# A change to a kernel

A Trainium2 kernel in raw Bass. Each change is traced through the code before it is run; then its result is given, and at the end why.

## The inputs

The reference program's inputs, by name, type and shape:

~~~text
x: float32 [8, 128, 256]
ctx_2048: float32 [8, 128, 256]
L0_attn_in_proj_w: float32 [768, 256]
L0_attn_dt_proj_w: float32 [256, 128]
L0_attn_dt_proj_b: float32 [256]
L0_attn_A_log: float32 [256, 32]
L0_attn_D_param: float32 [256]
L0_attn_out_proj_w: float32 [256, 256]
L0_attn_gate_w: float32 [704, 256]
L0_attn_up_w: float32 [704, 256]
L0_attn_down_w: float32 [256, 704]
L0_attn_norm1_w: float32 [256]
L0_attn_norm2_w: float32 [256]
L0_xattn_theta_w: float32 [64, 128]
L0_xattn_theta_b: float32 [64]
L0_xattn_phi_w: float32 [64, 128]
L0_xattn_phi_b: float32 [64]
L0_xattn_g_w: float32 [64, 128]
L0_xattn_g_b: float32 [64]
L0_xattn_ln_gamma: float32 [64, 256]
L0_xattn_ln_beta: float32 [64, 256]
L0_xattn_out_w: float32 [128, 64]
L0_xattn_out_b: float32 [128]
L0_ffn_gate_w: float32 [256, 8]
L0_ffn_gate_b: float32 [8]
L0_ffn_expert_w: float32 [8, 256, 256]
L0_ffn_expert_b: float32 [8, 256]
L1_attn_Wq: float32 [256, 256]
L1_attn_Wk: float32 [256, 256]
L1_attn_Wv: float32 [256, 256]
L1_attn_Wo: float32 [256, 256]
L1_xattn_decay: float32 []
L1_xattn_W_in: float32 [256, 256]
L1_xattn_b_in: float32 [256]
L1_xattn_W_out: float32 [256, 256]
L1_xattn_b_out: float32 [256]
L1_xattn_gamma: float32 [256]
L1_xattn_beta: float32 [256]
L1_ffn_W1: float32 [7, 256, 256]
L1_ffn_Wg: float32 [7, 256, 256]
L1_ffn_W2: float32 [7, 256, 256]
L1_ffn_Ws1: float32 [256, 256]
L1_ffn_Wsg: float32 [256, 256]
L1_ffn_Ws2: float32 [256, 256]
L1_ffn_gate_w: float32 [256, 7]
L1_ffn_gate_b: float32 [7]
L1_ffn_biases: float32 [7]
L2_attn_W_qkv: float32 [256, 768]
L2_attn_W_o: float32 [256, 256]
L2_xattn_ln_w: float32 [256]
L2_xattn_ln_b: float32 [256]
L2_xattn_wq: float32 [2048, 256]
L2_xattn_wq_scale: float32 []
L2_xattn_q_in_scale: float32 [256]
L2_xattn_wqx: float32 [2048, 256]
L2_xattn_wqx_scale: float32 []
L2_xattn_qx_in_scale: float32 [256]
L2_xattn_wk: float32 [1024, 256]
L2_xattn_wk_scale: float32 []
L2_xattn_k_in_scale: float32 [256]
L2_xattn_wv: float32 [1024, 256]
L2_xattn_wv_scale: float32 []
L2_xattn_v_in_scale: float32 [256]
L2_xattn_w_kv_x: float32 [2048, 256]
L2_xattn_qln_w: float32 [128]
L2_xattn_qln_b: float32 [128]
L2_xattn_kln_w: float32 [128]
L2_xattn_kln_b: float32 [128]
L2_xattn_qxln_w: float32 [128]
L2_xattn_qxln_b: float32 [128]
L2_xattn_kxln_w: float32 [128]
L2_xattn_kxln_b: float32 [128]
L2_xattn_wproj: float32 [256, 4096]
L2_xattn_proj_w_scale: float32 []
L2_xattn_proj_in_scale: float32 []
L2_xattn_proj_smooth: float32 [4096]
L2_ffn_W_up: float32 [1024, 256]
L2_ffn_b_up: float32 [1024]
L2_ffn_W_down: float32 [128, 1024]
L2_ffn_b_down: float32 [128]
L2_ffn_W_q: float32 [1024, 128]
L2_ffn_keys: float32 [8, 45, 2, 64]
L2_ffn_down_embed: float32 [2048, 128]
L2_ffn_up_embed: float32 [2048, 256]
L3_attn_Wq: float32 [256, 256]
L3_attn_bq: float32 [256]
L3_attn_Wk: float32 [64, 256]
L3_attn_bk: float32 [64]
L3_attn_Wv: float32 [64, 256]
L3_attn_bv: float32 [64]
L3_attn_Wo: float32 [256, 256]
L3_attn_bo: float32 [256]
L3_xattn_Wq: float32 [256, 256]
L3_xattn_Wg: float32 [256, 256]
L3_xattn_bg: float32 [256]
L3_xattn_Wkv: float32 [512, 256]
L3_xattn_Wo: float32 [256, 256]
L3_ffn_ln1_w: float32 [256]
L3_ffn_ln2_w: float32 [256]
L3_ffn_Wq: float32 [256, 256]
L3_ffn_Wk: float32 [256, 256]
L3_ffn_Wv: float32 [256, 256]
L3_ffn_Wo: float32 [256, 256]
L3_ffn_A: float32 [256, 16]
L3_ffn_B: float32 [16, 1024]
L3_ffn_W_in_base: float32 [1024, 256]
L3_ffn_W_up_base: float32 [1024, 256]
L3_ffn_W_down: float32 [256, 1024]
~~~

## The kernel

This version passes the check below. Parts that the changes do not touch are left out, as marked.

~~~python
from contextlib import ExitStack
import numpy as np
import concourse.bass as bass
from concourse import mybir
ACT = mybir.ActivationFunctionType
ALU = mybir.AluOpType
AX = mybir.AxisListType
F32 = mybir.dt.float32
BF16 = mybir.dt.bfloat16
I32 = mybir.dt.int32
U16 = mybir.dt.uint16
ds = bass.ds
# ... lines 13 to 101 left out
def build_program(nc, dram, out_d):
# ... lines 103 to 190 left out
    with stack:
        sbuf = stack.enter_context(nc.sbuf_tensor('sbuf', [128, 53100], F32))
        psum = stack.enter_context(nc.psum_tensor('psum', [128, 4096], F32))
        def view(memory, start, shape, dtype=F32):
            n = 1
            for d in shape:
                n *= d
            words = n if dtype in (F32, I32) else n // 2
            v = memory[:, start:start + words]
            if dtype is not F32:
                v = v.bitcast(dtype)
            if len(shape) > 1:
                names = 'abcd'[:len(shape)]
                v = v.rearrange(f"p ({' '.join(names)}) -> p {' '.join(names)}", **dict(zip(names, shape)))
            return v
        ident = view(sbuf, 0, [128])
# ... lines 207 to 226 left out
        st0 = view(sbuf, 43976, [64])
        u0 = view(sbuf, 44040, [256])
        un0 = view(sbuf, 44296, [256])
        unT0 = view(sbuf, 44552, [2, 128])
# ... lines 231 to 503 left out
        L2x_uT = view(psum, 3840, [2, 128])
# ... lines 505 to 530 left out
        cand = view(sbuf, 46408, [8, 8, 8])
        t8_p = [view(sbuf, 46920 + 64 * p, [8, 8]) for p in range(2)]
        q8_p = [view(sbuf, 47048 + 8 * p, [8]) for p in range(2)]
        d8 = view(sbuf, 47064, [8])
        top8s = view(sbuf, 47072, [2, 8, 8])
        zps = view(psum, 3072, [1024])
# ... lines 537 to 542 stand in the diff
        def L2f_pool_items(g):
            return sum(L2f_by_pool(i) for i in range(g))
        def L2f_dve_items(g):
            return g - L2f_pool_items(g)
        w_qg3 = view(sbuf, 7424, [2, 512])
        w_kv3 = view(sbuf, 8448, [2, 512])
# ... lines 549 to 637 left out
        L0x_start = {'bn': 8, 'stats': 8, 'lnvar': 4, 'rstd': 4, 'u': 8, 'xr': 4, 'max': 4, 'sub': 4, 'exp': 4, 'norm': 8, 'pT': 4, 'pTc': 4,
                     'cat': 3, 'sq': 8, 'sum': 4, 'ln': 4, 'factor': 2, 'prod': 12, 'bias': 4, 'silu': 12, 'proj': 8, 'resid': 4, 'const': 4}
        L1x_start = {'decay': 64, 'bn': 16, 'stats': 16, 'lnvar': 6, 'rstd': 6, 'ysum': 32, 'prod': 16, 'xr': 8, 'resid': 12}
        L2a_start = {'const': 8, 'factor': 6, 'bn': 32, 'stats': 32, 'lnvar': 12, 'rstd': 12, 'u': 16, 'uT': 4, 'unT': 4, 'qTc': 1, 'kTc': 4, 'v': 4,
                     'vc': 4, 'score': 4, 'prod': 24, 'max': 8, 'sub': 8, 'exp': 8, 'pT': 8, 'pTc': 8, 'o': 4, 'recip': 4, 'norm': 12, 'proj': 12,
                     'resid': 20}
        L2x_start = {'scaled': 2, 'sums': 4, 'centred': 5, 'bn': 38, 'stats': 38, 'ln': 8, 'factor': 7, 'u': 22, 'uT': 10, 'unT': 10, 'ratio': 4,
# ... lines 645 to 656 stand in the diff
                     'qTc': 81, 'kTc': 84, 'score': 116, 'mask': 129, 'max': 128, 'exp': 136, 'recip': 92, 'prob': 68, 'pT': 120, 'pTc': 120,
                     'o': 92, 'cat': 79, 'proj': 108, 'resid': 60, 'sub': 64, 'ur': 8, 'xr': 16, 'mod': 4, 'low': 4, 't': 4, 'gate': 20, 'up': 20,
                     'silu': 144, 'prod': 136}
        L0a_later_loaded = stack.enter_context(nc.semaphore('L0a_later_loaded'))
        L0a_stack_loaded = [stack.enter_context(nc.semaphore(f'L0a_stack{s}_loaded')) for s in range(4)]
        L0a_crep_loaded = [stack.enter_context(nc.semaphore(f'L0a_crep{p}_loaded')) for p in range(4)]
        bn_done = stack.enter_context(nc.semaphore('bn_done'))
        stats_done = stack.enter_context(nc.semaphore('stats_done'))
        lnvar_done = stack.enter_context(nc.semaphore('lnvar_done'))
        rstd_done = stack.enter_context(nc.semaphore('rstd_done'))
        u_done = stack.enter_context(nc.semaphore('u_done'))
        ur_done = stack.enter_context(nc.semaphore('ur_done'))
        uT_done = stack.enter_context(nc.semaphore('uT_done'))
        unT_done = stack.enter_context(nc.semaphore('unT_done'))
# ... lines 671 to 683 left out
        exp_done = stack.enter_context(nc.semaphore('exp_done'))
# ... lines 685 to 689 left out
        centred_done = stack.enter_context(nc.semaphore('centred_done'))
# ... lines 691 to 706 left out
        factor_done = stack.enter_context(nc.semaphore('factor_done'))
# ... lines 708 to 715 left out
        resid_done = stack.enter_context(nc.semaphore('resid_done'))
# ... lines 717 to 752 left out
        prep_done = stack.enter_context(nc.semaphore('prep_done'))
# ... lines 754 to 767 left out
        shift_done = stack.enter_context(nc.semaphore('shift_done'))
        simexp_done = stack.enter_context(nc.semaphore('simexp_done'))
        cand_done = stack.enter_context(nc.semaphore('cand_done'))
# ... lines 771 to 811 left out
        def _(sp):
# ... lines 813 to 844 left out
            sp.dma_start(b_g[:, :], b_g_d.to_broadcast([128, 64])).then_inc(L0x_w_loaded, 16)
# ... lines 846 to 1258 left out
        def _(act):
# ... lines 1260 to 1483 left out
            for b in range(4):
# ... lines 1485 to 1494 left out
                act.activation(st1[:, 9:10], st1[:, 8:9], ACT.Exp, scale=-0.5).then_inc(L1a_scalar_done, 1)
# ... lines 1496 to 1505 left out
                act.activation(unT0[:, 0:2, :], ps0[:, 0, 0:256], ACT.Copy).then_inc(L1a_scalar_done, 1)
                act.wait_ge(L1a_matmul_done, 12*b + 14)
                act.activation(unT1[:, 0:2, :], ps1[:, 0, 0:256], ACT.Copy).then_inc(L1a_scalar_done, 1)
            def L1x_rstd(a, b, c):
                act.wait_ge(stats_done, L1x_start['stats'] + b)
                act.activation(L1x_lnv[:, a:b], L1x_mv[:, a:b, 1], ACT.Ln, bias=eps5[:, 0:1]).then_inc(lnvar_done, 1)
                act.wait_ge(lnvar_done, L1x_start['lnvar'] + c)
                act.activation(L1x_r[:, a:b], L1x_lnv[:, a:b], ACT.Exp, scale=-0.5).then_inc(rstd_done, 1)
# ... lines 1514 to 1523 left out
            act.activation(st0[:, 9:10], st0[:, 8:9], ACT.Exp, scale=-0.5).then_inc(L1f_scalar_done, 1)
            act.wait_ge(L1f_scalar_done, 14)
            act.activation(st1[:, 9:10], st1[:, 8:9], ACT.Exp, scale=-0.5).then_inc(L1f_scalar_done, 1)
# ... lines 1527 to 1531 left out
            for b in range(4):
# ... lines 1533 to 1545 left out
                act.activation(pr1_0[:, :], lg1_0[:, :], ACT.Exp, accum_out=st0[:, 17:18]).then_inc(L1f_scalar_done, 1)
                act.activation(pr1_1[:, :], lg1_1[:, :], ACT.Exp, accum_out=st1[:, 17:18]).then_inc(L1f_scalar_done, 1)
# ... lines 1548 to 1550 left out
                act.activation(st0[:, 9:10], st0[:, 8:9], ACT.Exp, scale=-0.5).then_inc(L1f_scalar_done, 1)
                act.wait_ge(L1f_scalar_done, 23*b + 25)
                act.activation(st1[:, 9:10], st1[:, 8:9], ACT.Exp, scale=-0.5).then_inc(L1f_scalar_done, 1)
# ... lines 1554 to 1588 left out
                act.activation(unT0[:, 0:2, :], ps0[:, 0, 0:256], ACT.Copy).then_inc(L1f_scalar_done, 1)
                act.wait_ge(L1f_matmul_done, 34*b + 31)
                act.activation(unT1[:, 0:2, :], ps1[:, 0, 0:256], ACT.Copy).then_inc(L1f_scalar_done, 1)
            def L2x_factor(n):
                act.wait_ge(stats_done, L2x_start['stats'] + n + 1)
                act.activation(st0[:, 8:9], st0[:, 7:8], ACT.Ln, scale=1.0 + 1e-5, bias=eps2[:, 0:1]).then_inc(ln_done, 1)
                act.wait_ge(ln_done, L2x_start['ln'] + n + 1)
                act.activation(st0[:, 9:10], st0[:, 8:9], ACT.Exp, scale=-0.5).then_inc(factor_done, 1)
            def L2x_unT(n):
                act.wait_ge(uT_done, L2x_start['uT'] + n + 1)
                if n > 0:
                    act.wait_ge(ratio_done, L2x_start['ratio'] + 4 * n)
                for c in range(2):
                    last = act.activation(unT0[:, c, :], (L2x_uT_first if n == 0 else L2x_uT)[:, c, :], ACT.Identity, scale=lnb2[:, 0, c:c + 1], bias=lnb2[:, 1, c:c + 1])
                last.then_inc(unT_done, 1)
# ... lines 1604 to 1609 left out
            def L2a_rstd(a, b, c):
                act.wait_ge(stats_done, L2a_start['stats'] + b - 2)
                act.activation(L2a_lnv[:, a:b], L2a_mv[:, a:b, 1], ACT.Ln, bias=eps5[:, 0:1]).then_inc(lnvar_done, 1)
                act.wait_ge(lnvar_done, L2a_start['lnvar'] + c)
                act.activation(L2a_r[:, a:b], L2a_lnv[:, a:b], ACT.Exp, scale=-0.5).then_inc(rstd_done, 1)
            def L2a_unTc(n):
                act.wait_ge(uT_done, L2a_start['uT'] + n - 1)
                act.activation(L2a_unT[:, :, :], L2a_front[:, 0:256], ACT.Copy).then_inc(unT_done, 1)
            def L2a_qTc(n):
                act.wait_ge(k_done, n + 1)
                if n > 0:
                    act.wait_ge(score_done, L2a_start['score'] + n)
# ... lines 1622 to 1629 left out
            def L2a_exp(n, a):
                act.wait_ge(sub_done, L2a_start['sub'] + 2 * n + a + 1)
                act.activation(L2a_P[a][:, :, :], L2a_P[a][:, :, :], ACT.Exp, scale=0.25).then_inc(exp_done, 1)
# ... lines 1633 to 1664 left out
                    act.wait_ge(L2x_w_loaded, 96)
                    L2x_unT(0)
            def L2f_rstd(n):
                if n > 1:
                    act.preload_act_table_set('natural_log_exp_and_others')
                act.wait_ge(stats_done, L2f_start['stats'] + 2 * n + 2)
# ... lines 1671 to 1676 stand in the diff
                    act.wait_ge(ratio_done, L2x_start['ratio'] + 32)
                act.activation(unT0[:, 0:2, :], L2x_uT[:, :, :] if n == 0 else pro[:, 0:256].rearrange('p (c s) -> p c s', c=2), ACT.Copy).then_inc(unT_done, 1)
            def L2f_he(n, a, b):
                act.wait_ge(up_done, L2f_start['up'] + n + 1)
                for j in range(a, b):
                    last = act.activation(he[:, j, :], pro[:, 128 * j:128 * j + 128], ACT.Silu, bias=b_u2[:, j:j + 1])
                if b == 8:
                    last.then_inc(he_done, 1)
            def L2x_squares(i):
                act.wait_ge(q_done, L2x_start['q'] + i + 1)
                if i > 0:
# ... lines 1688 to 1696 left out
            def L2x_rstd(i):
# ... lines 1698 to 1702 left out
                act.activation(rstd[:, :], lnvar[:, :], ACT.Exp, scale=-0.5).then_inc(rstd_done, 1)
            def L2x_qkT(i):
                part = i // 4 % 2
                act.wait_ge(qT_done, i + 1)
                if i > 0:
                    act.wait_ge(score_done, L2x_start['score'] + i)
                act.activation(qT2[:, :, :], L2x_qT[:, :, :], ACT.Identity, scale=nw2[:, part, 0:1], bias=nw2[:, part, 1:2]).then_inc(qTc_done, 1)
                act.wait_ge(kT_done, i + 1)
                act.activation(kT2[:, :, :], L2x_kT[:, :, :], ACT.Identity, scale=nws[:, part, 0:1], bias=nws[:, part, 1:2]).then_inc(kTc_done, 1)
            def L2x_exp(i):
# ... lines 1713 to 1715 left out
                for h in range(4):
                    last = act.activation(prob[:, h, :], L2x_s[:, h, :], ACT.Exp, bias=smax[:, h:h + 1], accum_out=esum[:, h:h + 1])
                last.then_inc(exp_done, 1)
# ... lines 1719 to 1754 left out
            def L2f_h2T(n):
                act.wait_ge(down_done, L2f_start['down'] + n + 1)
                act.activation(h2T_p[n % 2][:, :], pro[:, 0:128], ACT.Identity, bias=b_d2[:, 0:1]).then_inc(h2T_done, 1)
            def L2f_qc(n):
                act.wait_ge(q_done, L2f_start['q'] + n + 1)
                act.activation(qc[:, :, :], pro[:, :], ACT.Copy).then_inc(qc_done, 1)
            def L2f_simc(n):
                act.wait_ge(score_done, L2f_start['score'] + n + 1)
                act.activation(sim_p[n % 2][:, :, :, :], pro.rearrange('p (q c) -> p q c', q=2)[:, :, 0:360].rearrange('p q (h k) -> p q h k', h=8), ACT.Copy).then_inc(simc_done, 1)
# ... lines 1764 to 1770 stand in the diff
                act.wait_ge(stats_done, L3a_start['stats'] + n + 1)
                act.activation(st0[:, 8:9], st0[:, 7:8], ACT.Ln, bias=eps5[:, 0:1]).then_inc(lnvar_done, 1)
                act.wait_ge(lnvar_done, L3a_start['lnvar'] + n + 1)
                act.activation(st0[:, 9:10], st0[:, 8:9], ACT.Exp, scale=-0.5).then_inc(rstd_done, 1)
            def L3a_unT(n):
                act.wait_ge(uT_done, L3a_start['uT'] + n + 1)
                act.activation(unT0[:, 0:2, :], L3a_front[:, 0:256], ACT.Copy).then_inc(unT_done, 1)
            def L3a_qTc(n):
                act.wait_ge(q_done, L3a_start['q'] + n + 1)
                if n > 1:
                    act.wait_ge(score_done, L3a_start['score'] + 4 * n - 4)
                for c in range(2):
                    last = act.activation(L3a_qT[n % 2][:, c, :], L3a_front[:, 128 * c:128 * c + 128], ACT.Identity, bias=b_q3[:, c:c + 1])
# ... lines 1784 to 1805 left out
            for n in range(8):
                for s in range(16):
# ... lines 1808 to 1822 left out
                    if n < 7:
# ... lines 1824 to 1826 left out
                            L2f_h2T(n + 1)
                        if s == 5:
                            L2f_qc(n + 1)
                        if s == 6:
                            L2f_simc(n + 1)
                        if s == 10:
# ... lines 1833 to 1838 stand in the diff
            L2f_gt(7, 1)
            def L3a_exp(p):
                act.wait_ge(sub_done, L3a_start['sub'] + p + 1)
                act.activation(L3a_P[p % 2][:, :, :], L3a_P[p % 2][:, :, :], ACT.Exp, scale=0.3535533905932738).then_inc(exp_done, 1)
            def L3a_pTc(p):
                act.wait_ge(pT_done, L3a_start['pT'] + p + 1)
# ... lines 1845 to 1859 left out
            def L3x_rstd(n):
# ... lines 1861 to 1863 left out
                act.activation(L3x_st[:, n, 9:10], L3x_st[:, n, 8:9], ACT.Exp, scale=-0.5).then_inc(L3x_rstd_done, 1)
            def L3x_unTc(n):
                act.wait_ge(L3x_uT_done, n + 1)
                if n > 1:
                    act.wait_ge(gate_done, L3x_start['gate'] + n - 1)
                act.activation(L3x_unT[n % 2][:, :, :], L3x_uTp[:, :], ACT.Copy).then_inc(L3x_unT_done, 1)
            def L3x_kexp(n):
                act.wait_ge(clip_done, L3x_start['clip'] + n + 1)
                act.activation(L3x_km[n % 2][:, :], L3x_km[n % 2][:, :], ACT.Exp).then_inc(expo_done, 1)
            def L3x_vcopy(n):
                act.wait_ge(clip_done, L3x_start['clip'] + n + 1)
                if n > 1:
                    act.wait_ge(summary_done, L3x_start['summary'] + n - 1)
                act.activation(L3x_v[n % 2][:, :, 0:128], L3x_C[:, 256:512].rearrange('p (c e) -> p c e', c=2), ACT.Copy).then_inc(vc_done, 1)
            def L3x_qexp(n):
                act.wait_ge(oclip_done, L3x_start['oclip'] + n + 1)
                act.activation(L3x_qm[n % 2][:, :], L3x_qm[n % 2][:, :], ACT.Exp).then_inc(oexpo_done, 1)
            def L3x_gexp(n):
                act.wait_ge(prep_done, L3x_start['prep'] + n + 1)
                act.activation(L3x_e[n % 2][:, :, :], L3x_g[n % 2][:, :, :], ACT.Exp).then_inc(exp_done, 1)
            def L3x_gln(n):
                act.wait_ge(exp_done, L3x_start['exp'] + n + 1)
                act.activation(L3x_e[n % 2][:, :, :], L3x_e[n % 2][:, :, :], ACT.Ln, bias=one[:, 0:1]).then_inc(ln_done, 1)
            def L3x_dln(n):
                act.wait_ge(oq_done, L3x_start['oq'] + n + 1)
                act.activation(L3x_r[n % 2][:, :, :], L3x_ND[n % 2][:, 256:512], ACT.Ln, bias=eps6[:, 0:1]).then_inc(ratio_done, 1)
            def L3x_rexp(n):
                act.wait_ge(sum_done, L3x_start['sum'] + n + 1)
                act.activation(L3x_r[n % 2][:, :, :], L3x_r[n % 2][:, :, :], ACT.Exp, scale=-1.0).then_inc(factor_done, 1)
# ... lines 1893 to 1922 left out
            def L3f_rstd(a, b, c):
                act.wait_ge(stats_done, L3f_start['stats'] + b)
# ... lines 1925 to 1927 left out
                act.activation(L3f_st[:, a:b, 10:12], L3f_st[:, a:b, 8:10], ACT.Exp, scale=-0.5).then_inc(rstd_done, 1)
            def L3f_unT(n):
                act.wait_ge(uT_done, L3f_start['uT'] + n + 1)
# ... lines 1931 to 1934 left out
                last.then_inc(unT_done, 1)
            def L3f_qTc(n):
                act.wait_ge(q_done, L3f_start['q'] + n + 1)
                if n > 0:
                    act.wait_ge(score_done, L3f_start['score'] + n)
# ... lines 1940 to 1947 left out
            def L3f_exp(n, a):
                act.wait_ge(sub_done, L3f_start['sub'] + 2 * n + a + 1)
                act.activation(L3f_P[a][:, :, :], L3f_P[a][:, :, :], ACT.Exp, scale=0.25).then_inc(exp_done, 1)
# ... lines 1951 to 1963 left out
            def L3f_silu(n, h):
                act.wait_ge(gate_done, L3f_start['gate'] + 2 * n + h + 1)
# ... lines 1966 to 2024 left out
        def _(dve):
            dve.wait_ge(x_loaded, 16)
            def L0a_stats(a, b):
                for n in range(a, b):
                    dve.bn_stats(L0a_bn[:, n, :], x[:, n, :]).then_inc(bn_done, 1)
                for n in range(a, b):
                    dve.wait_ge(bn_done, n + 1)
                    dve.bn_aggr(L0a_mv[:, n, :], L0a_bn[:, n, :]).then_inc(stats_done, 1)
# ... lines 2033 to 2611 left out
            def L2a_stats(a, b):
                for n in range(a, b):
                    dve.bn_stats(L2a_bn[:, n, :], x[:, n, :]).then_inc(bn_done, 1)
                for n in range(a, b):
                    dve.wait_ge(bn_done, L2a_start['bn'] + n - 1)
                    dve.bn_aggr(L2a_mv[:, n, :], L2a_bn[:, n, :]).then_inc(stats_done, 1)
            def L2a_keys(n):
                dve.wait_ge(qTc_done, L2a_start['qTc'] + n + 1)
                if n > 0:
                    dve.wait_ge(score_done, L2a_start['score'] + n)
                dve.tensor_tensor(L2a_kM[:, :, :, :], L2a_front[:, 256:512].rearrange('p (c s) -> p c s', c=2).unsqueeze(2).to_broadcast([128, 2, 2, 128]), L2a_mask2[:, None, :].unsqueeze(3).to_broadcast([128, 2, 2, 128]), ALU.mult).then_inc(kTc_done, 1)
            def L2a_bias(n, a):
                dve.wait_ge(score_done, L2a_start['score'] + n + 1)
                if n == 0 and a == 1:
                    dve.wait_ge(centred_done, L2x_start['centred'] + 8)
# ... lines 2627 to 2641 left out
            def L2a_resid(n):
                dve.wait_ge(proj_done, L2a_start['proj'] + n + 1)
                dve.tensor_tensor(x[:, n, :], L2a_out[:, :], x[:, n, :], ALU.add).then_inc(resid_done, 1)
# ... lines 2645 to 2654 left out
            dve.wait_ge(factor_done, L2a_start['factor'] + 1)
# ... lines 2656 to 2686 left out
            dve.wait_ge(resid_done, L2a_start['resid'] + 8)
            def L2f_stats(n):
                if n > 0:
                    dve.wait_ge(u_done, L2f_start['u'] + n)
                dve.bn_stats(st0[:, 0:6], x[:, n, :]).then_inc(stats_done, 1)
                dve.wait_ge(stats_done, L2f_start['stats'] + 2 * n + 1)
                dve.bn_aggr(st0[:, 6:8], st0[:, 0:6]).then_inc(stats_done, 1)
            def L2f_u(n):
                dve.wait_ge(factor_done, L2f_start['factor'] + n + 1)
                if n > 0:
                    dve.wait_ge(uT_done, L2f_start['uT'] + n)
                else:
                    dve.wait_ge(uT_done, L2x_start['uT'] + 8)
                dve.tensor_scalar(u0[:, :], x[:, n, :], st0[:, 6:7], st0[:, 9:10], ALU.subtract, ALU.mult).then_inc(u_done, 1)
# ... lines 2701 to 2703 left out
            def L2x_norm(i):
# ... lines 2705 to 2707 left out
                dve.tensor_tensor(qk[:, 0:4, :], L2x_q[:, :, :], rstd[:, 0:4].unsqueeze(2).to_broadcast([128, 4, 128]), ALU.mult)
                dve.tensor_tensor(qk[:, 4:6, :], L2x_k[:, :, :], rstd[:, 4:6].unsqueeze(2).to_broadcast([128, 2, 128]), ALU.mult).then_inc(norm_done, 1)
            def L2x_max(i):
                dve.wait_ge(score_done, L2x_start['score'] + i + 1)
                dve.tensor_reduce(smax[:, :], L2x_s[:, :, :], AX.X, ALU.max, negate=True).then_inc(max_done, 1)
            def L2x_recip(i):
                dve.wait_ge(exp_done, L2x_start['exp'] + i + 1)
# ... lines 2715 to 2717 left out
            def L2x_smooth(i):
                c = 4 * (i % 8)
                dve.wait_ge(o_done, L2x_start['o'] + i + 1)
                dve.tensor_tensor(ratio[:, :, :], L2x_o[:, :, :], smr[:, c:c + 4].unsqueeze(2).to_broadcast([128, 4, 128]), ALU.mult).then_inc(smooth_done, 1)
# ... lines 2722 to 2729 left out
            def L2x_resid(n):
                dve.wait_ge(proj_done, L2x_start['proj'] + 8 * n + 8)
                if n < 6:
                    dve.wait_ge(unT_done, L2x_start['unT'] + n + 3)
                if n == 6:
                    dve.wait_ge(unT_done, L2f_start['unT'] + 1)
                dve.scalar_tensor_tensor(x[:, n, :], L2x_out[:, :], wps[:, 0:1], x[:, n, :], ALU.mult, ALU.add).then_inc(resid_done, 1)
            for i in range(67):
# ... lines 2738 to 2756 left out
                if i == 57:
                    L2f_u(0)
                if i == 60:
                    L2f_stats(1)
                if i == 62:
                    L2f_u(1)
# ... lines 2763 to 2765 left out
            dve.wait_ge(resid_done, L2x_start['resid'] + 8)
            dve.wait_ge(L2f_w_loaded, 128)
            def L3a_stats(n):
                if n > 0:
                    dve.wait_ge(u_done, L3a_start['u'] + n)
                dve.bn_stats(st0[:, 0:6], x[:, n, :]).then_inc(bn_done, 1)
                dve.wait_ge(bn_done, L3a_start['bn'] + n + 1)
                dve.bn_aggr(st0[:, 6:8], st0[:, 0:6]).then_inc(stats_done, 1)
            def L3a_u(n):
                dve.wait_ge(rstd_done, L3a_start['rstd'] + n + 1)
                if n > 0:
                    dve.wait_ge(uT_done, L3a_start['uT'] + n)
                else:
                    dve.wait_ge(uT_done, L2f_start['uT'] + 8)
                dve.tensor_scalar(u0[:, :], x[:, n, :], st0[:, 6:7], st0[:, 9:10], ALU.subtract, ALU.mult).then_inc(u_done, 1)
            def L3a_keys(n):
                dve.wait_ge(qTc_done, L3a_start['qTc'] + n + 1)
                if n > 1:
                    dve.wait_ge(score_done, L3a_start['score'] + 4 * n - 4)
                for c in range(2):
                    last = dve.scalar_tensor_tensor(L3a_kR[n % 2][:, c, :, :], L3a_front[:, 256 + 128 * c:384 + 128 * c].unsqueeze(1).to_broadcast([128, 4, 128]), b_k3[:, c:c + 1], L3a_mask4[:, :].unsqueeze(2).to_broadcast([128, 4, 128]), ALU.add, ALU.mult)
# ... lines 2787 to 2792 left out
            def L2f_top(n):
                dve.wait_ge(simc_done, n + 1)
                if n > 0:
                    dve.wait_ge(cand_done, n)
                    dve.wait_ge(sub_done, L2f_start['sub'] + n)
                for p in range(2):
                    for h in range(8):
                        last = dve.max(top8[:, p, h, :], sim_p[n % 2][:, p, h, :])
                last.then_inc(max_done, 1)
                dve.wait_ge(max_done, L2f_start['max'] + n + 1)
                dve.tensor_tensor(top8s[:, :, :, :], top8[:, :, :, :], top8[:, :, :, 0:1].to_broadcast([128, 2, 8, 8]), ALU.subtract).then_inc(shift_done, 1)
# ... lines 2804 to 2810 stand in the diff
                last.then_inc(best_done, 1)
                dve.wait_ge(best_done, 2 * n + 1)
                dve.tensor_reduce(d8[:, :], t8[:, :, :], AX.X, ALU.add).then_inc(best_done, 1)
                dve.wait_ge(best_done, 2 * n + 2)
                dve.reciprocal(q8[:, :], d8[:, :]).then_inc(thresh_done, 1)
# ... lines 2816 to 2841 left out
            def L2f_resid(n):
                dve.wait_ge(proj_done, L2f_start['proj'] + n + 1)
                dve.tensor_tensor(x[:, n, :], pro[:, 512:768], x[:, n, :], ALU.add).then_inc(resid_done, 1)
            L2f_top(0)
            L2f_thresh(0)
            for n in range(8):
                for s in range(16):
# ... lines 2849 to 2864 left out
                    if n == 7 and s == 13:
                        dve.wait_ge(L3a_w_loaded, 128)
                        dve.wait_ge(const_done, L3a_start['const'] + 1)
                        L3a_keys(0)
                    if n < 7:
                        if s == 4 and n < 6:
# ... lines 2871 to 2878 stand in the diff
            def L3a_max(p):
                dve.wait_ge(score_done, L3a_start['score'] + p + 1)
                if p > 1:
                    dve.wait_ge(sub_done, L3a_start['sub'] + p - 1)
                dve.tensor_reduce(L3a_mx[p % 2][:, :], L3a_S[p % 2][:, :, :], AX.X, ALU.max).then_inc(max_done, 1)
            def L3a_sub(p):
# ... lines 2885 to 2887 left out
                dve.tensor_tensor(L3a_P[p % 2][:, :, :], L3a_S[p % 2][:, :, :], L3a_mx[p % 2][:, :].unsqueeze(2).to_broadcast([128, 8, 128]), ALU.subtract).then_inc(sub_done, 1)
            def L3a_norm(b):
# ... lines 2890 to 2897 left out
                dve.tensor_tensor(L3a_ao[n % 2][:, 128 * c:128 * c + 128].rearrange('p (r h d) -> p h r d', r=4, h=4), L3a_oq[:, :, :, 0:8], L3a_rec[c][:, :, :].unsqueeze(3).to_broadcast([128, 4, 4, 8]), ALU.mult).then_inc(norm_done, 1)
            def L3a_resid(n):
                dve.wait_ge(bias_done, L3a_start['bias'] + n + 1)
                dve.wait_ge(proj_done, L3a_start['proj'] + n + 1)
                dve.tensor_tensor(x[:, n, :], L3a_out[:, :], x[:, n, :], ALU.add).then_inc(resid_done, 1)
            def L3x_stats(n):
                dve.wait_ge(resid_done, L3a_start['resid'] + n + 1)
# ... lines 2905 to 2907 left out
            def L3x_kmin(n):
                dve.wait_ge(context_done, L3x_start['context'] + n + 1)
                dve.tensor_scalar(L3x_km[n % 2][:, :], L3x_C[:, 0:256], 0.0, None, ALU.min).then_inc(clip_done, 1)
            def L3x_kmap(n):
                dve.wait_ge(expo_done, L3x_start['expo'] + n + 1)
                dve.wait_ge(vc_done, L3x_start['vc'] + n + 1)
                if n > 1:
                    dve.wait_ge(summary_done, L3x_start['summary'] + n - 1)
                dve.scalar_tensor_tensor(L3x_k[n % 2][:, :, :], L3x_C[:, 0:256].rearrange('p (c e) -> p c e', c=2), 0.0, L3x_km[n % 2][:, :].rearrange('p (c e) -> p c e', c=2), ALU.max, ALU.add).then_inc(k_done, 1)
            def L3x_blocks(n):
                dve.wait_ge(summary_done, L3x_start['summary'] + n + 1)
                if n > 1:
                    dve.wait_ge(oq_done, L3x_start['oq'] + n - 1)
                dve.tensor_tensor(L3x_BD[n % 2][:, :].rearrange('p (a h e) -> p a h e', a=4, h=8), L3x_S[:, :].rearrange('p (a h e) -> p a h e', a=4, h=8), mask16[:, None, :].unsqueeze(3).to_broadcast([128, 4, 8, 16]), ALU.mult).then_inc(spread_done, 1)
            def L3x_qmin(n):
                dve.wait_ge(gate_done, L3x_start['gate'] + n + 1)
                if n > 1:
                    dve.wait_ge(sum_done, L3x_start['sum'] + n - 1)
# ... lines 2926 to 2928 left out
                last.then_inc(prep_done, 1)
            def L3x_qmap(n):
                dve.wait_ge(oexpo_done, L3x_start['oexpo'] + n + 1)
                if n > 1:
                    dve.wait_ge(oq_done, L3x_start['oq'] + n - 1)
                dve.scalar_tensor_tensor(L3x_q[n % 2][:, :, :], L3x_Q[n % 2][:, 0:256].rearrange('p (c e) -> p c e', c=2), 0.0, L3x_qm[n % 2][:, :].rearrange('p (c e) -> p c e', c=2), ALU.max, ALU.add).then_inc(qT_done, 1)
            def L3x_quotient(n):
                dve.wait_ge(factor_done, L3x_start['factor'] + n + 1)
                if n > 1:
                    dve.wait_ge(proj_done, L3x_start['proj'] + n - 1)
                dve.tensor_tensor(L3x_a[n % 2][:, :, :].rearrange('p c e -> p (c e)'), L3x_ND[n % 2][:, 0:256], L3x_r[n % 2][:, :, :].rearrange('p c e -> p (c e)'), ALU.mult).then_inc(norm_done, 1)
            def L3x_resid(n):
                dve.wait_ge(proj_done, L3x_start['proj'] + n + 1)
                dve.tensor_tensor(x[:, n, :], L3x_O[:, :], x[:, n, :], ALU.add).then_inc(resid_done, 1)
# ... lines 2943 to 2979 left out
            def L3f_stats(n):
                dve.wait_ge(resid_done, L3x_start['resid'] + n + 1)
                dve.bn_stats(L3f_st[:, n, 0:6], x[:, n, :]).then_inc(bn_done, 1)
                dve.wait_ge(bn_done, L3f_start['bn'] + n + 1)
                dve.bn_aggr(L3f_st[:, n, 6:8], L3f_st[:, n, 0:6]).then_inc(stats_done, 1)
            def L3f_hidden(n):
                dve.wait_ge(rstd_done, L3f_start['rstd'] + min(n, 2) + 1)
                if n > 0:
                    dve.wait_ge(uT_done, L3f_start['uT'] + n)
                dve.tensor_scalar(L3f_u[:, :], x[:, n, :], L3f_st[:, n, 6:7], L3f_st[:, n, 11:12], ALU.subtract, ALU.mult).then_inc(u_done, 1)
            def L3f_keys(n):
                dve.wait_ge(qTc_done, L3f_start['qTc'] + n + 1)
                if n > 0:
                    dve.wait_ge(score_done, L3f_start['score'] + n)
                dve.tensor_tensor(L3f_kM[:, :, :, :], L3f_front[:, 256:512].rearrange('p (c s) -> p c s', c=2).unsqueeze(2).to_broadcast([128, 2, 2, 128]), L3f_mask2[:, None, :].unsqueeze(3).to_broadcast([128, 2, 2, 128]), ALU.mult).then_inc(kTc_done, 1)
            def L3f_max(n, a):
                dve.wait_ge(score_done, L3f_start['score'] + n + 1)
                if n > 0:
                    dve.wait_ge(pT_done, L3f_start['pT'] + 2 * n + a - 1)
                dve.tensor_tensor(L3f_P[a][:, :, :], L3f_S8[a][:, :, :], causal[:, None, :].to_broadcast([128, 8, 128]), ALU.add).then_inc(mask_done, 1)
                dve.wait_ge(mask_done, L3f_start['mask'] + 2 * n + a + 1)
                dve.tensor_reduce(L3f_mx[a][:, :], L3f_P[a][:, :, :], AX.X, ALU.max).then_inc(max_done, 1)
            def L3f_sub(n, a):
                dve.wait_ge(max_done, L3f_start['max'] + 2 * n + a + 1)
                dve.tensor_tensor(L3f_P[a][:, :, :], L3f_P[a][:, :, :], L3f_mx[a][:, :].unsqueeze(2).to_broadcast([128, 8, 128]), ALU.subtract).then_inc(sub_done, 1)
            def L3f_sums(n, a):
                dve.wait_ge(exp_done, L3f_start['exp'] + 2 * n + a + 1)
# ... lines 3007 to 3013 left out
            def L3f_lowrank(n):
                dve.wait_ge(tanh_done, n + 1)
                dve.wait_ge(low_done, L3f_start['low'] + n + 1)
                if n > 0:
                    dve.wait_ge(gate_done, L3f_start['gate'] + 2 * n)
                dve.scalar_tensor_tensor(L3f_t[0:16, :], L3f_md[0:16, :], 0.1, L3f_low[0:16, :], ALU.mult, ALU.mult).then_inc(t_done, 1)
            def L3f_product(n, h):
                dve.wait_ge(silu_done, L3f_start['silu'] + 2 * n + h + 1)
                dve.wait_ge(up_done, L3f_start['up'] + 2 * n + h + 1)
# ... lines 3023 to 3025 left out
            def L3f_resid(n):
                dve.wait_ge(proj_done, L3f_start['proj'] + n + 1)
                dve.wait_ge(xr_done, L3f_start['xr'] + n + 1)
                dve.tensor_tensor(x[:, n, :], L3f_front[:, 0:256], x[:, n, :], ALU.add).then_inc(resid_done, 1)
# ... lines 3030 to 3090 left out
        def _(pe):
# ... lines 3092 to 3462 left out
            for b in range(4):
# ... lines 3464 to 3575 left out
                for j in range(4):
                    for k in range(2):
                        last = pe.matmul(ps0[:, 2, 128 * j:128 * j + 128], w_gu1[:, k, 3584 + 128 * j:3584 + 128 * j + 128], unT0[:, k, :], start=k == 0, stop=k == 1)
# ... lines 3579 to 3583 left out
                for k in range(2):
                    last = pe.transpose(ps0[:, 0, 128 * k:128 * k + 128], u0[:, 128 * k:128 * k + 128], ident[:, :])
                last.then_inc(L1f_matmul_done, 1)
                for k in range(2):
                    last = pe.transpose(ps1[:, 0, 128 * k:128 * k + 128], u1[:, 128 * k:128 * k + 128], ident[:, :])
# ... lines 3589 to 3608 left out
            def L2x_uTr(n):
                pe.wait_ge(u_done, L2x_start['u'] + n + 1)
                out = L2x_uT_first if n == 0 else L2x_uT
                for c in range(2):
                    last = pe.transpose(out[:, c, :], u0[:, 128 * c:128 * c + 128], ident[:, :])
                last.then_inc(uT_done, 1)
            def L2a_uTr(n):
                pe.wait_ge(u_done, L2a_start['u'] + n - 1)
                if n > 0:
                    pe.wait_ge(vc_done, L2a_start['vc'] + n)
                for c in range(2):
                    last = pe.transpose(L2a_front[:, 128 * c:128 * c + 128], L2a_u[:, 128 * c:128 * c + 128], ident[:, :])
                last.then_inc(uT_done, 1)
            def L2a_qk(n):
                un = (unT0, unT1)[n] if n < 2 else L2a_unT
                if n == 0:
                    pe.wait_ge(L1f_scalar_done, 109)
                elif n == 1:
                    pe.wait_ge(vc_done, L2a_start['vc'] + 1)
                else:
                    pe.wait_ge(unT_done, L2a_start['unT'] + n - 1)
# ... lines 3630 to 3633 left out
            def L2a_value(n):
                pe.wait_ge(kTc_done, L2a_start['kTc'] + n + 1)
                for c in range(2):
                    last = pe.matmul(L2a_front[:, 0:256], ((unT0, unT1)[n] if n < 2 else L2a_unT)[:, c, :], w_qkv2[:, c, 512:768], start=c == 0, stop=c == 1)
# ... lines 3638 to 3646 left out
            def L2a_pTr(n, a):
                pe.wait_ge(exp_done, L2a_start['exp'] + 2 * n + a + 1)
                if 2 * n + a > 0:
                    pe.wait_ge(pTc_done, L2a_start['pTc'] + 2 * n + a)
                for h in range(8):
                    last = pe.transpose(L2a_pT[:, h, :], L2a_P[a][:, h, :], ident[:, :])
                last.then_inc(pT_done, 1)
            def L2a_pv(n):
                pe.wait_ge(pTc_done, L2a_start['pTc'] + 2 * n + 2)
                pe.wait_ge(vc_done, L2a_start['vc'] + n + 1)
                pe.wait_ge(const_done, L2a_start['const'] + 1)
                if n > 0:
                    pe.wait_ge(resid_done, L2a_start['resid'] + n)
# ... lines 3660 to 3676 left out
            for i in range(9):
# ... lines 3678 to 3688 left out
                    L2a_pTr(i, 0)
                if i < 6:
                    L2a_uTr(i + 2)
                if i > 0:
                    L2a_project(i - 1)
                if i == 7:
                    L2x_uTr(0)
            def L2f_uT(n):
                pe.wait_ge(u_done, L2f_start['u'] + n + 1)
                for k in range(2):
                    last = pe.transpose(L2x_uT[:, k, :] if n == 0 else pro[:, 128 * k:128 * k + 128], u0[:, 128 * k:128 * k + 128], ident[:, :])
# ... lines 3700 to 3705 stand in the diff
                    for k in range(2):
                        last = pe.matmul(pro[:, 128 * j:128 * j + 128], w_u2[:, k, 128 * j:128 * j + 128], unT0[:, k, :], start=k == 0, stop=k == 1)
                if b == 8:
                    last.then_inc(up_done, 1)
            def L2f_down(n):
                pe.wait_ge(he_done, n + 1)
                for k in range(8):
                    last = pe.matmul(pro[:, 0:128], w_d2[:, k, :], he[:, k, :], start=k == 0, stop=k == 7)
                last.then_inc(down_done, 1)
            def L2f_query(n):
                pe.wait_ge(h2T_done, n + 1)
                for j in range(8):
                    last = pe.matmul(pro[:, 128 * j:128 * j + 128], w_q2f[:, 128 * j:128 * j + 128], h2T_p[n % 2][:, :], start=True, stop=True)
                last.then_inc(q_done, 1)
            def L2x_project(i):
# ... lines 3721 to 3723 left out
                if i == 0:
                    pe.wait_ge(centred_done, L2x_start['centred'] + 8)
# ... lines 3726 to 3748 left out
            def L2x_qkTr(i):
                pe.wait_ge(norm_done, L2x_start['norm'] + i + 1)
                for h in range(4):
                    last = pe.transpose(L2x_qT[:, h, :], qk[:, h, :], ident[:, :])
                last.then_inc(qT_done, 1)
                pe.wait_ge(vc_done, L2x_start['vc'] + i + 1)
                for h in range(2):
                    last = pe.transpose(L2x_kT[:, h, :], qk[:, 4 + h, :], ident[:, :])
                last.then_inc(kT_done, 1)
            def L2x_scores(i):
                pe.wait_ge(kTc_done, L2x_start['kTc'] + i + 1)
                if i > 0:
                    pe.wait_ge(exp_done, L2x_start['exp'] + i)
# ... lines 3762 to 3764 left out
            def L2x_pTr(i):
# ... lines 3766 to 3768 left out
                for h in range(4):
                    last = pe.transpose(L2x_pT[:, h, :], prob[:, h, :], ident[:, :])
# ... lines 3771 to 3778 left out
            def L2x_proj(i):
                pe.wait_ge(cat_done, L2x_start['cat'] + i + 1)
                if i % 8 == 0 and i > 0:
                    pe.wait_ge(resid_done, L2x_start['resid'] + i // 8)
                if i % 8 == 0 and i < 56:
                    pe.wait_ge(unT_done, L2x_start['unT'] + i // 8 + 2)
                if i == 56:
                    pe.wait_ge(unT_done, L2f_start['unT'] + 1)
# ... lines 3787 to 3823 left out
            def L3a_uTr(n):
                pe.wait_ge(u_done, L3a_start['u'] + n + 1)
# ... lines 3826 to 3831 left out
                last.then_inc(uT_done, 1)
            def L3a_qk(n):
                pe.wait_ge(unT_done, L3a_start['unT'] + n + 1)
# ... lines 3835 to 3843 left out
            def L3a_value(n):
                if n > 0:
                    pe.wait_ge(unT_done, L3a_start['unT'] + n + 1)
                    pe.wait_ge(vc_done, L3a_start['vc'] + n)
# ... lines 3848 to 3888 left out
            pe.wait_ge(resid_done, L2x_start['resid'] + 8)
# ... lines 3890 to 4333 left out
~~~

## The check

Each version is built for the chip and then run in the instruction-level simulator with its race detector on. The run must end, and the outputs must be finite and agree with the reference within bounds. A version can fail by a data race, a semaphore race, a deadlock, NaN or inf, wrong values, a read of memory that it has not written, or a refusal by the build. The simulator fills memory that was never written with NaN and refuses most reads of bytes that still belong to an earlier tile. The race detector takes semaphore waits and drains, with what follows from them, as order. Queue order serves between TensorE's matmuls and transposes, except in the row-tile case below; on another engine it does not order a compute instruction's write after an earlier compute instruction's read, whatever the distance. It also counts as data races, when nothing orders them, two engines on one PSUM bank and 32-partition quadrant, reads included; two matmuls from different row tiles of one tiling mode into one bank and quadrant; and two Pool instructions in which different Q7 cores both read or both write the same 16 partitions, the cores being counted from each operand's start partition. A wait on an engine's compute instruction covers its earlier compute instructions. Most reads of SBUF or PSUM bytes last written under another tensor's name are refused, padding included.

## Change 1, to the kernel above

~~~diff
--- before.py
+++ after.py
@@ -537,6 +537,7 @@
         Mps = view(psum, 1024, [1024])
         Gps = view(psum, 2048, [8, 128])
         pro = view(psum, 0, [1024])
+        top8e = view(psum, 360, [8, 8])
         L2f_pool_heads = (2, 5)
         def L2f_by_pool(g):
             return g % 8 in L2f_pool_heads
@@ -645,12 +646,12 @@
                      'clip': 2, 'expo': 4, 'magic': 4, 'sum': 8, 'q': 1, 'k': 8, 'v': 12, 'sq': 12, 'ss': 4, 'lnvar': 13, 'rstd': 13, 'norm': 20,
                      'vc': 12, 'qTc': 9, 'kTc': 12, 'score': 12, 'max': 24, 'exp': 24, 'recip': 12, 'prob': 4, 'pT': 24, 'pTc': 24, 'o': 12,
                      'cat': 7, 'proj': 20, 'resid': 28, 'hi': 5, 'mid': 5, 'lo': 5}
-        L2f_start = {'stats': 46, 'ln': 16, 'factor': 15, 'u': 30, 'uT': 18, 'unT': 18, 'up': 12, 'down': 4, 'q': 65, 'score': 76, 'max': 88,
+        L2f_start = {'stats': 46, 'ln': 16, 'factor': 15, 'u': 30, 'centred': 13, 'prep': 11, 'uT': 18, 'unT': 18, 'up': 12, 'down': 4, 'q': 65, 'score': 76, 'max': 88,
                      'sub': 24, 'exp': 88, 'mask': 1, 'prod': 40, 'silu': 16, 'sum': 40, 'proj': 84, 'resid': 36}
         L3a_start = {'const': 9, 'bn': 46, 'stats': 62, 'u': 38, 'uT': 26, 'unT': 26, 'q': 73, 'v': 76, 'lnvar': 77, 'rstd': 77, 'norm': 84,
                      'vc': 76, 'qTc': 73, 'kTc': 76, 'score': 84, 'max': 96, 'exp': 96, 'recip': 76, 'pT': 88, 'pTc': 88, 'o': 76, 'cat': 71,
                      'proj': 92, 'resid': 44, 'sub': 32, 'aoT': 4, 'bias': 8}
-        L3x_start = {'context': 1, 'clip': 34, 'expo': 36, 'k': 72, 'vc': 84, 'summary': 1, 'spread': 8, 'gate': 12, 'oclip': 64, 'prep': 11,
+        L3x_start = {'context': 1, 'clip': 34, 'expo': 36, 'k': 72, 'vc': 84, 'summary': 1, 'spread': 8, 'gate': 12, 'oclip': 64, 'prep': 17,
                      'oexpo': 64, 'exp': 128, 'qT': 64, 'ln': 24, 'osum': 64, 'oq': 16, 'ratio': 36, 'sum': 168, 'factor': 23, 'norm': 100,
                      'proj': 100, 'resid': 52}
         L3f_start = {'const': 10, 'bn': 54, 'stats': 70, 'u': 46, 'uT': 34, 'unT': 34, 'q': 81, 'v': 84, 'ss': 68, 'lnvar': 85, 'rstd': 85, 'vc': 92,
@@ -1671,6 +1672,15 @@
                 act.activation(st0[:, 8:9], st0[:, 7:8], ACT.Ln, bias=eps5[:, 0:1]).then_inc(ln_done, 1)
                 act.wait_ge(ln_done, L2f_start['ln'] + n + 1)
                 act.activation(st0[:, 9:10], st0[:, 8:9], ACT.Exp, scale=-0.5).then_inc(factor_done, 1)
+            def L2f_standard(n):
+                act.wait_ge(stats_done, L2f_start['stats'] + 2 * n + 2)
+                act.activation(st0[:, 10:11], st0[:, 6:7], ACT.Copy, scale=-1.0).then_inc(prep_done, 1)
+                act.wait_ge(uT_done, L2f_start['uT'] + n)
+                act.wait_ge(prep_done, L2f_start['prep'] + n - 1)
+                act.activation(u0[:, :], x[:, n, :], ACT.Identity, bias=st0[:, 10:11]).then_inc(centred_done, 1)
+                act.wait_ge(centred_done, L2f_start['centred'] + n - 1)
+                act.wait_ge(factor_done, L2f_start['factor'] + n + 1)
+                act.activation(u0[:, :], u0[:, :], ACT.Copy, scale=st0[:, 9:10]).then_inc(u_done, 1)
             def L2f_unT(n):
                 act.wait_ge(uT_done, L2f_start['uT'] + n + 1)
                 if n == 0:
@@ -1764,7 +1774,8 @@
             def L2f_exp(n):
                 act.preload_act_table_set('natural_log_exp_and_others')
                 act.wait_ge(shift_done, n + 1)
-                act.activation(top8s[:, :, :, :], top8s[:, :, :, :], ACT.Exp).then_inc(exp_done, 1)
+                act.activation(top8e[:, :, :], top8s[:, 0, :, :], ACT.Exp)
+                act.activation(top8s[:, 1, :, :], top8s[:, 1, :, :], ACT.Exp).then_inc(exp_done, 1)
                 act.wait_ge(sub_done, L2f_start['sub'] + n + 1)
                 act.activation(sim_p[n % 2][:, :, :, :], sim_p[n % 2][:, :, :, :], ACT.Exp).then_inc(simexp_done, 1)
             def L3a_rstd(n):
@@ -1833,6 +1844,8 @@
                             L2f_exp(n + 1)
                             if n < 6:
                                 L2f_rstd(n + 2)
+                        if s == 12 and n < 6:
+                            L2f_standard(n + 2)
                         if s == 15 and n < 6:
                             L2f_unT(n + 2)
             L2f_silu(127)
@@ -2804,7 +2817,7 @@
             def L2f_thresh(n):
                 t8, q8 = t8_p[n % 2], q8_p[n % 2]
                 dve.wait_ge(exp_done, L2f_start['exp'] + n + 1)
-                dve.tensor_tensor(cand[:, :, :, :], top8s[:, 0, :, :].unsqueeze(3).to_broadcast([128, 8, 8, 8]), top8s[:, 1, :, :].unsqueeze(2).to_broadcast([128, 8, 8, 8]), ALU.mult).then_inc(cand_done, 1)
+                dve.tensor_tensor(cand[:, :, :, :], top8e[:, :, :].unsqueeze(3).to_broadcast([128, 8, 8, 8]), top8s[:, 1, :, :].unsqueeze(2).to_broadcast([128, 8, 8, 8]), ALU.mult).then_inc(cand_done, 1)
                 dve.wait_ge(cand_done, n + 1)
                 for h in range(8):
                     last = dve.max(t8[:, h, :], cand[:, h, :, :])
@@ -2871,8 +2884,6 @@
                             L2f_stats(n + 2)
                         if s == 7:
                             L2f_top(n + 1)
-                        if s == 13 and n < 6:
-                            L2f_u(n + 2)
                         if s == 15:
                             L2f_thresh(n + 1)
             L3a_values(0)
@@ -3700,6 +3711,8 @@
                 last.then_inc(uT_done, 1)
             def L2f_up(n, a, b):
                 pe.wait_ge(unT_done, L2f_start['unT'] + n + 1)
+                if n > 0:
+                    pe.wait_ge(cand_done, n)
                 if n > 2:
                     pe.wait_ge(resid_done, L2f_start['resid'] + n - 2)
                 for j in range(a, b):
~~~

### Trace

1. The hunks in order.
 - `top8e = view(psum, 360, [8, 8])` is a new PSUM view over words 360 to 423.
 - `L2f_start` gains `'centred': 13, 'prep': 11`, and L3x `prep` goes from 11 to 17.
 - `L2f_standard(n)` is new on ACT. It touches st0, u0, x, `prep_done`, `centred_done` and `u_done`.
 - `L2f_exp` is split: half 0 goes to `top8e`, half 1 stays in `top8s`.
 - The ACT loop calls `L2f_standard(n + 2)` at s == 12 for n < 6.
 - `L2f_thresh` reads `top8e` on DVE.
 - DVE no longer calls `L2f_u(n + 2)` at s == 13.
 - `L2f_up` on PE gains `wait_ge(cand_done, n)` for n > 0.

2. Counts. `L2f_standard` runs for items 2 to 7, which is six times.
 - `prep_done`: the base is 11 and the wait is `L2f_start['prep'] + n - 1`. Item 2 waits 12, item 4 waits 14, item 7 waits 17. L3x now starts from 17, which agrees.
 - `centred_done`: L2x has base 5, and its consumers wait `L2x_start['centred'] + 8`, which is 13. Item 2 waits 14 and item 7 waits 19. No printed L3 table has a centred entry.
 - `u_done`: items 0 and 1 still come from DVE (i == 57 and i == 62), and items 2 to 7 come from ACT, so the total stays 8. L3a still starts at 38 = 30 + 8.

3. Is u0 safe to overwrite in `L2f_standard(2)`? The line is `act.wait_ge(uT_done, L2f_start['uT'] + n)`, which waits 18 + 2 = 20. That means the transposes of items 0 and 1 have read u0. For item 7 it waits 25, which is items 0 to 6. The last activation reads u0 in place after the `centred_done` wait, so the read after write on ACT is ordered by a semaphore. This closes.

4. Is st0 safe? The Copy reads st0[6:7] after `stats_done` reaches 46 + 2n + 2, the `bn_aggr` of item n. st0[10:11] is written and then waited on through `prep_done`. st0[9:10] is waited on through `factor_done`. The next `L2f_stats(n + 1)` on DVE waits `u_done` at 30 + n + 1, the last ACT reader of item n, before it rewrites st0[0:8]. The next Ln and Exp on ACT wait for those stats, so st0[8:10] is ordered too, as is the next write of st0[10:11].
 L3a's first `bn_aggr` follows item 7's reads if its unprinted call stands after `L2f_thresh(7)`: that waits exp_done for item 7, but `L2f_exp(7)` is at s == 10 of n = 6 while standard(7) was at s == 12 of n = 5, earlier on ACT. The call site is left out.

5. Is the ACT arithmetic right? u0 = x + (-mean), then times rstd. This equals subtract then multiply. Identity with a [128,1] bias and Copy with a [128,1] scale are ordinary ACTIVATE operands. The Trainium skill puts copy and identity in every table set, so no table change is owed. `x[:, n, :]` was last written by the L2x residual on DVE, before the stats that are waited on.

6. Legality of `top8e`. ACT writes fp32 to PSUM, and DVE reads one PSUM tensor and one SBUF tensor. Words 360 to 423 lie in bank 0 (0 to 511). `sim` occupies 0:360 of each 512-word half of `pro`, so no score byte overlaps. The first read of `top8e` follows `exp_done`, whose increment is on the second activation and covers the first. The write is therefore before the read.

7. Who else uses bank 0 between the write and the read of `top8e`? Candidate writers on PE include:
 - `L2f_uT`: `pro[:, 128*k:128*k+128]`, words 0 to 255, bank 0.
 - `L2f_up`: words 0 to 1023, banks 0 and 1.
 - `L2f_down`: words 0 to 127.
 - `L2f_query`: all of `pro`.
 - The output projection lands in 512:768, which is bank 1 only.

 ACT's `L2f_unT` also reads words 0 to 255 of bank 0.

8. Is ACT's write in `L2f_exp(n + 1)` ordered with them? It waits `shift_done`, which follows `L2f_top`, `simc_done` and the scores of item n + 1. The next bank 0 writer is `L2f_uT(n + 2)`, which waits `u_done`. That is now incremented by ACT at s == 12, after the s == 10 exponentials. A wait on ACT's instruction covers earlier ones, so write before transpose is ordered.

9. Is DVE's read ordered with `L2f_up(n + 2)`? `pe.wait_ge(cand_done, n)` with item n + 2 waits for n + 2 candidate products, which are items 0 to n + 1. Item 2 waits 2 and item 7 waits 7. The read in `L2f_thresh(n + 1)` is covered, and down and query follow up on the PE queue. This closes.

10. Is DVE's read ordered with `L2f_uT(n + 2)`? Take n = 0. ACT at s == 10 runs `L2f_exp(1)`, and `exp_done` reaches 88 + 2. At s == 12 it runs `L2f_standard(2)`, and `u_done` reaches 33. PE's `L2f_uT(2)` has one wait, `pe.wait_ge(u_done, L2f_start['u'] + n + 1)`, which is 33. It then transposes into words 0 to 255, bank 0, all four quadrants. DVE's `L2f_thresh(1)` at s == 15 waits `exp_done` only and reads words 360 to 423 of bank 0, all 128 partitions. `cand_done` is waited on in `L2f_up(2)`, which comes after `L2f_unT(2)` and so after the transpose.

11. Could an order run the other way, from transpose to read? DVE would have to wait on `uT_done` for item 2, or on something later, before `L2f_thresh(1)`. The removed `L2f_u(2)` waited only for item 1, and it is gone. `L2f_thresh` itself waits `exp_done`, which ACT reaches before it even starts the standardising. Nothing printed orders the two.
 Bytes are disjoint, but the Trainium skill's PSUM page guards by bank and quadrant, and a different address in the same bank still collides. The check counts this as a data race.

12. Also in the same window: ACT's `L2f_unT(2)` at s == 15 waits `uT_done` at 21 and reads words 0 to 255 of bank 0 while DVE may be reading `top8e`. Reads against reads count too, and `cand_done` is not waited on there. The same repeats for n = 1 to 5, for example `L2f_uT(5)` against `L2f_thresh(4)` at n = 3.

13. What stays unseen: the PE loop's call site of `L2f_uT(n + 2)` and DVE's s == 13 to 15 neighbours. A hidden wait just before that call could order it. It would have to name `cand_done` or something later, and the wait added inside `L2f_up` would then be needless for items 2 to 7. ACT blocks at s == 15 of trip n for this transpose, so PE must issue it about that time, beside `L2f_thresh(n + 1)`.

14. Weighing. Counts, u0, st0 and operand rules hold as far as printed. The bank shared by `top8e` and the `L2f_uT` target has no ordering on printed lines: PE write against DVE read, then ACT read against DVE read. Values would likely still be right, so the race detector is the first to object. The forecast is a data race by PSUM bank conflict.

Verdict before the run: it fails with a data race (chance of passing: 12 in 100).

### Result

The version failed with a data race.

~~~text
PsumBankConflict: PSUM bank conflict (core 0): Activation WRITE(psum) and the earlier PE WRITE(psum) both use PSUM bank 0, partitions 0-31, and nothing orders them: the earlier instruction is PE instruction #4457 and engine Activation is only synchronized with PE instructions through #4453.
Prior Instruction I-17997 :  PE Matmult out=[dt.float32@psum_set+128:[[4096, 128], [1, 128]]] in=[dt.float32@sbuf_set:[[53100, 128], [1, 128]], dt.float32@sbuf_set+44168:[[53100, 128], [1, 128]]] start_tensor_calc=True stop_tensor_calc=True is_transpose=True tile_size=(128, 128) tile_position=(0, 0)  update:S[uT_done]++1
Current Instruction I-5117 : ACT Activation wait:S[shift_done]>=1 out=[dt.float32@psum_set+360:[[4096, 128], [1, 64]]] in=[dt.float32@sbuf_set+47072:[[53100, 128], [1, 64]], 0, 1, 0] func=ActivationFunctionType.Exp 
~~~

## Trying a fix

The message sets `Activation WRITE(psum)` at word 360, the first half of `L2f_exp(0)` (`shift_done` >= 1), against PE's transpose #4457 at word 128. Its input, word 44168, is the second half of u0 and it increments `uT_done`, so it is `L2f_uT(1)`. Item 1's u0 comes from DVE at i == 62, so `u_done` does not put that transpose after item 0's exponential, as step 8 shows for later items. The line `top8e = view(psum, 360, [8, 8])` brought the write into bank 0. The `cand_done` wait in `L2f_up` comes after the transpose. One `cand_done` wait in `L2f_uT` orders ACT's write and DVE's read before the transpose, and so before ACT's `L2f_unT` read, which also mends steps 10 to 12. So that PE need not wait for DVE's s == 15, `L2f_thresh` takes the slot of the removed `L2f_u`.

~~~diff
--- before.py
+++ after.py
@@ -2885,5 +2885,5 @@
                         if s == 7:
                             L2f_top(n + 1)
-                        if s == 15:
+                        if s == 13:
                             L2f_thresh(n + 1)
             L3a_values(0)
@@ -3707,4 +3707,6 @@
             def L2f_uT(n):
                 pe.wait_ge(u_done, L2f_start['u'] + n + 1)
+                if n > 0:
+                    pe.wait_ge(cand_done, n)
                 for k in range(2):
                     last = pe.transpose(L2x_uT[:, k, :] if n == 0 else pro[:, 128 * k:128 * k + 128], u0[:, 128 * k:128 * k + 128], ident[:, :])
~~~

`cand_done` >= n covers the product of item n - 1, hence its `top8e` write and read, before bank 0 is transposed into. ACT knows PE only through #4453 at `L2f_exp(0)`, so that exponential does not need the transpose; for later items s == 13 is where the passing kernel made u0. The risks are a hidden reader of `t8_p` or `q8_p` not yet ordered at s == 13, and another hidden user of bank 0. Both look unlikely, so a pass is likely. Chance of passing: 80 in 100.

The patched version passed the check.

The run confirms that one `cand_done` wait before the transposes clears the reported race, and that the build and the simulator accept it; the patched version was not run on a chip. It cures the fault and keeps `top8e`. What it gives up is the freedom to transpose item n + 2 before item n + 1's candidate product. The `cand_done` wait left in `L2f_up` is now redundant. The move of `L2f_thresh` was not tested alone, so its need is unproven.

## Why change 1 failed

The rule is from the check: two engines may not use one PSUM bank and quadrant unordered, whatever the bytes. Before the change `L2f_exp` wrote SBUF and `L2f_thresh` read SBUF, so these lines shared no bank with the transposes. The PSUM page of the Trainium skill says that such an overlap raises `PSUM_COLLISION`, mostly drops the ScalarE write and gives a colliding reader mostly wrong data, so a chip can be harmed too, where the accesses overlap in time.

The trace in hindsight. The forecast of a data race on bank 0, with `cand_done` waited on too late, was right, but the named pair is not the reported one. Steps 10 and 11 decided it with `L2f_uT(2)` against `L2f_thresh(1)`, PE write against DVE read.

Step 8 is incomplete where it closes "so write before transpose is ordered". That holds from `L2f_exp(1)` on, but the step leaves out `L2f_exp(0)`, whose neighbour `L2f_uT(1)` waits for a `u_done` that DVE gives. Step 14's list, "PE write against DVE read, then ACT read against DVE read", therefore lacks ACT write against PE write.

The pairs of steps 10 and 12 were not reported; the patched version orders them as well. Step 13's doubt about unprinted call sites stays open for those pairs.

To carry over. When a buffer moves into a PSUM bank that other engines use, check each write and read against every use of that bank and quadrant by another engine, and include the items handled before the loop, whose signals may come from another engine than the later items' do.
